# Attention block loop on the tensor engine: value products split into four groups and interleaved with scores, window projections and probability transposes, sharing bank 7

A Trainium2 kernel in raw Bass, reviewed for correctness before it was run.

## The reference

~~~python
import numpy as np
import jax
import jax.numpy as jnp
def _softmax(x, axis=-1):
    return jax.nn.softmax(x, axis=axis)
def _gelu(x):
    return jax.nn.gelu(x, approximate=True)
def _silu(x):
    return jax.nn.silu(x)
def _sigmoid(x):
    return jax.nn.sigmoid(x)
def _layernorm(x, axis=-1, eps=1e-05):
    m = jnp.mean(x, axis=axis, keepdims=True)
    v = jnp.var(x, axis=axis, keepdims=True)
    return (x - m) / jnp.sqrt(v + eps)
def _scatter_add(tgt, idx, src, axis=0):
    return tgt.at[idx].add(src)
def _segment_sum(src, seg, n):
    return jax.ops.segment_sum(src, seg, n)
kernel_name = 'mk_gnn_resnorm_d2_gnn_r16_cf1a6d'
def setup_inputs(seed: int=0):
    np.random.seed(seed)
    _w = jnp.asarray
    def _rec_inputs():
        import jax
        import jax.numpy as jnp
        _gk = jax.random.key(seed)
        x = -0.000202 + 1 * jax.random.normal(jax.random.fold_in(_gk, 1), (6250, 128), jnp.float32)
        src = jax.random.randint(jax.random.fold_in(_gk, 2), (200000,), 0, 6250, jnp.int32)
        dst = jax.random.randint(jax.random.fold_in(_gk, 3), (200000,), 0, 6250, jnp.int32)
        _o = jnp.argsort(dst, stable=True)
        src = src[_o]
        dst = dst[_o]
        edge_type_8 = jax.random.randint(jax.random.fold_in(_gk, 13), (200000,), 0, 8, jnp.int32)
        node_type_4 = jax.random.randint(jax.random.fold_in(_gk, 14), (6250,), 0, 4, jnp.int32)
        return (x, src, dst, edge_type_8, node_type_4)
    x, src, dst, edge_type_8, node_type_4 = _rec_inputs()
    def _L0_gnn_setup():
        import jax, jax.numpy as jnp
        import numpy as np
        N_NODES = 3125
        N_EDGES = 37500
        D = 128
        key = jax.random.key(seed)
        k1, k2, k3, k4, k5 = jax.random.split(key, 5)
        x = jax.random.normal(k1, (N_NODES, D), dtype=jnp.float32)
        W = jax.random.normal(k2, (D, 2 * D), dtype=jnp.float32) * (1.0 / np.sqrt(2 * D))
        b = jax.random.normal(k3, (D,), dtype=jnp.float32) * 0.01
        src = jax.random.randint(k4, (N_EDGES,), 0, N_NODES, dtype=jnp.int32)
        dst = jax.random.randint(k5, (N_EDGES,), 0, N_NODES, dtype=jnp.int32)
        return {'x': x, 'W': W, 'b': b, 'src': src, 'dst': dst}
    _L0_gnn_all = _L0_gnn_setup()
    _L0_gnn_in = {k: v for k, v in _L0_gnn_all.items() if k in ('W', 'b')}
    del _L0_gnn_all
    def _L1_gnn_setup():
        import jax, jax.numpy as jnp
        import numpy as np
        import math
        HIDDEN = 128
        N_NODES = 3125
        N_EDGES = 50000
        N_NTYPES = 4
        N_ETYPES = 8
        def _type_matmul(h, W, types):
            out = jnp.zeros_like(h)
            for t in range(W.shape[0]):
                out = out + jnp.where((types == t)[:, None], h @ W[t], 0.0)
            return out
        def _sparse_softmax(scores, indices, n_segments):
            seg_max = jnp.maximum(jax.ops.segment_max(scores, indices, num_segments=n_segments), -1000000000.0)
            exp_s = jnp.exp(scores - seg_max[indices])
            seg_sum = jax.ops.segment_sum(exp_s, indices, num_segments=n_segments)
            return exp_s / (seg_sum[indices] + 1e-10)
        key = jax.random.key(seed)
        ks = jax.random.split(key, 10)
        x = jax.random.normal(ks[0], (N_NODES, HIDDEN), dtype=jnp.float32)
        edge_index = jax.random.randint(ks[1], (2, N_EDGES), 0, N_NODES, dtype=jnp.int64 if jax.config.read('jax_enable_x64') else jnp.int32)
        edge_type = jax.random.randint(ks[2], (N_EDGES,), 0, N_ETYPES, dtype=jnp.int32)
        node_type = jax.random.randint(ks[3], (N_NODES,), 0, N_NTYPES, dtype=jnp.int32)
        W_Q = jax.random.normal(ks[4], (N_NTYPES, HIDDEN, HIDDEN), dtype=jnp.float32) * 0.02
        W_K = jax.random.normal(ks[5], (N_NTYPES, HIDDEN, HIDDEN), dtype=jnp.float32) * 0.02
        W_V = jax.random.normal(ks[6], (N_NTYPES, HIDDEN, HIDDEN), dtype=jnp.float32) * 0.02
        W_edge = jax.random.normal(ks[7], (N_ETYPES, HIDDEN, HIDDEN), dtype=jnp.float32) * 0.02
        mu = jnp.ones((N_ETYPES,), dtype=jnp.float32)
        return {'x': x, 'edge_index': edge_index, 'edge_type': edge_type, 'node_type': node_type, 'W_Q': W_Q, 'W_K': W_K, 'W_V': W_V, 'W_edge': W_edge, 'mu': mu}
    _L1_gnn_all = _L1_gnn_setup()
    _L1_gnn_in = {k: v for k, v in _L1_gnn_all.items() if k in ('W_Q', 'W_K', 'W_V', 'W_edge', 'mu')}
    del _L1_gnn_all
    return {'x': x, 'src': src, 'dst': dst, 'edge_type_8': edge_type_8, 'node_type_4': node_type_4, 'L0_gnn_W': _L0_gnn_in['W'], 'L0_gnn_b': _L0_gnn_in['b'], 'L1_gnn_W_Q': _L1_gnn_in['W_Q'], 'L1_gnn_W_K': _L1_gnn_in['W_K'], 'L1_gnn_W_V': _L1_gnn_in['W_V'], 'L1_gnn_W_edge': _L1_gnn_in['W_edge'], 'L1_gnn_mu': _L1_gnn_in['mu']}
def reference(x, src, dst, edge_type_8, node_type_4, L0_gnn_W, L0_gnn_b, L1_gnn_W_Q, L1_gnn_W_K, L1_gnn_W_V, L1_gnn_W_edge, L1_gnn_mu):
    import jax
    import jax.numpy as jnp
    def _L0_gnn_ref(x, W, b, src, dst):
        import jax, jax.numpy as jnp
        import numpy as np
        N_NODES = 3125
        N_EDGES = 37500
        D = 128
        N = x.shape[0]
        neigh_sum = jax.ops.segment_sum(x[src], dst, num_segments=N)
        deg = jax.ops.segment_sum(jnp.ones_like(src, dtype=x.dtype), dst, num_segments=N)
        mean = neigh_sum / jnp.maximum(deg, 1.0)[:, None]
        neigh_agg = jnp.where(deg[:, None] > 0, mean, x)
        h = jnp.concatenate([x, neigh_agg], axis=-1)
        return jax.nn.relu(h @ W.T + b)
    def _L1_gnn_ref(x, edge_index, edge_type, node_type, W_Q, W_K, W_V, W_edge, mu):
        import jax, jax.numpy as jnp
        import numpy as np
        import math
        HIDDEN = 128
        N_NODES = 3125
        N_EDGES = 50000
        N_NTYPES = 4
        N_ETYPES = 8
        def _type_matmul(h, W, types):
            out = jnp.zeros_like(h)
            for t in range(W.shape[0]):
                out = out + jnp.where((types == t)[:, None], h @ W[t], 0.0)
            return out
        def _sparse_softmax(scores, indices, n_segments):
            seg_max = jnp.maximum(jax.ops.segment_max(scores, indices, num_segments=n_segments), -1000000000.0)
            exp_s = jnp.exp(scores - seg_max[indices])
            seg_sum = jax.ops.segment_sum(exp_s, indices, num_segments=n_segments)
            return exp_s / (seg_sum[indices] + 1e-10)
        N, d = x.shape
        scale = math.sqrt(d)
        src, dst = (edge_index[0], edge_index[1])
        Q = _type_matmul(x, W_Q, node_type)
        K = _type_matmul(x, W_K, node_type)
        V = _type_matmul(x, W_V, node_type)
        q_dst = Q[dst]
        k_src = K[src]
        k_t = _type_matmul(k_src, W_edge, edge_type)
        scores = jnp.sum(q_dst * k_t, axis=-1) / scale
        scores = scores * mu[edge_type]
        attn = _sparse_softmax(scores, dst, N)
        weighted_v = V[src] * attn[:, None]
        out = jax.ops.segment_sum(weighted_v, dst, num_segments=N)
        return out
    edge_index = jnp.stack([src, dst])
    x = _layernorm(x + _L0_gnn_ref(x, L0_gnn_W, L0_gnn_b, src, dst), axis=-1)
    x = _layernorm(x + _L1_gnn_ref(x, edge_index, edge_type_8, node_type_4, L1_gnn_W_Q, L1_gnn_W_K, L1_gnn_W_V, L1_gnn_W_edge, L1_gnn_mu), axis=-1)
    return x
_drawn_inputs = setup_inputs
def setup_inputs(seed=0):
    import zlib
    import numpy as np
    out = dict(_drawn_inputs(seed))
    spreads = {'L1_gnn_mu': (1.0, 0.6)}
    factors = {'L0_gnn_b': 8.0, 'L1_gnn_W_Q': 8.0, 'L1_gnn_W_K': 8.0, 'L1_gnn_W_edge': 8.0}
    for name, (base, spread) in spreads.items():
        noise = np.random.default_rng([zlib.crc32(name.encode()), seed]).standard_normal(out[name].shape)
        drawn = base * np.exp(spread * noise) if base else spread * noise
        out[name] = jnp.asarray(drawn.astype(out[name].dtype))
    for name, factor in factors.items():
        out[name] = (out[name] * factor).astype(out[name].dtype)
    return out
~~~

## The kernel before

This version passed the check below.

Parts that the change does not touch are left out, as marked.

~~~python
from collections import namedtuple
from contextlib import ExitStack
import concourse.bass as bass
from concourse import mybir
ALU = mybir.AluOpType
ACT = mybir.ActivationFunctionType
AX = mybir.AxisListType.X
F32 = mybir.dt.float32
BF16 = mybir.dt.bfloat16
I32 = mybir.dt.int32
U32 = mybir.dt.uint32
P = 128
RUN = 8
COLS = 2 * RUN
BLOCK = COLS * P
WIN = 64
EDGE = WIN // 2
NW = 7
GCOLS = 18
HALF = 7
PERIOD = 2 * HALF + GCOLS
HOT_RING = 9
BATCH = 3
SLOTS1 = 3
NEG = -2.0 ** 100
FAR_PLACE = 2.0 ** 14
NONE = 1.0e9
LN_EPS = 1e-5
SUM_EPS = 1e-10
Block = namedtuple("Block", "b par u fill")
Tile = namedtuple("Tile", "t k turn")
def gnn_kernel(nc, x, src, dst, etype, ntype, w0, b0, wq, wk, wv, we, mu, out):
    N, D = x.shape
    E = src.shape[0]
    NT = wq.shape[0]
    ET = we.shape[0]
    assert D == P and NT * D == 512 and ET * D == 1024
    TILES = -(-N // P)
    LAST = N - (TILES - 1) * P
    NPAD = TILES * P
    NBLK = -(-E // BLOCK)
    EDGE_COLS = NBLK * COLS
    PAIRS1 = -(-(NPAD + EDGE) // P)
    ROWS1 = PAIRS1 * P
    assert NBLK == NPAD // WIN and NBLK % 2 == 0 and PAIRS1 == TILES + 1
    NCOLS = -(-E // P)
    CBLKS = -(-NCOLS // P)
    CFULL = E // P
    CTAIL = E - CFULL * P
    NAT = CBLKS * P
    NGR = NAT // PERIOD
    SLOTS = GCOLS * NW
    KEYS = TILES * NW
    KEY_W = KEYS + KEYS % 2
    BATCHES = GCOLS // BATCH
    MID = KEYS // 2
    TW = 3 * D + 2
    assert (NCOLS - 1) % PERIOD >= 2 * HALF
    ND = TILES
    RUNS = 3
    AWAY = 1.0e6
    FAR_TILE = 125
    FAR_TILES = N // FAR_TILE
    COPY = 50
    GEN_PAIRS = (TILES + 1) // 2
    FAR_RUNS = NAT // 2
    LOOPS = (TILES - 3) // 2
    assert TILES * PERIOD >= NCOLS and NBLK == 2 * TILES and TILES % 2 == 1 and CFULL // P == CBLKS - 1 and CTAIL > 0
    assert FAR_TILES * FAR_TILE == N and N % COPY == 0 and NPAD + FAR_TILE <= ROWS1 and COPY <= P - EDGE
    SCALE = float(D) ** -0.5
    with ExitStack() as ctx:
        def sb(name, shape, dt=F32):
            return ctx.enter_context(nc.sbuf_tensor(name, shape, dt))
        def sem(name):
            return ctx.enter_context(nc.semaphore(name))
        table = nc.dram_tensor("kv_table", (NPAD * ET, 2 * D), F32, kind="Internal").ap()
        table_rows = table.rearrange("(n e) c -> n (e c)", e=ET)
        x1_dram = nc.dram_tensor("x1_rows", (ROWS1, D), F32, kind="Internal").ap()
        typed_dram = nc.dram_tensor("x1_typed", (D, NT, ROWS1), F32, kind="Internal").ap()
        digit_dram = nc.dram_tensor("digit_rows", (3, NBLK * BLOCK), BF16, kind="Internal").ap()
        part_dram = nc.dram_tensor("x_part_rows", (NPAD, TW), BF16, kind="Internal").ap()
        y_dram = nc.dram_tensor("y_all", (2 * ROWS1, D), F32, kind="Internal").ap()
        SUMS = TILES * TW // 2 + TILES % 2 + HOT_RING * (KEY_W + P) // 2 + 2 * (D + 1) + 4 * P
# ... lines 84 to 91 left out
        digits = sb("digits", [P, 3, NAT], BF16)
        work = sb("work", [P, 2 * NAT + 2 * NT * D])
        ring = sb("ring", [P, 4 * COLS * 2 * D])
        stage = sb("stage", [P, 2], U32)
        identf = sb("identf", [P, P])
# ... lines 97 to 158 left out
        by_type = lambda t: t.rearrange("p (t d) -> p t d", d=D)
        by_window = lambda t: t.rearrange("p (t w) -> p t w", w=WIN)
        keep = SLOTS1 * COLS * 2 * D
        ring_part, ring_high = parts(ring, [0], keep), parts(ring, [keep + NT * D], 4 * COLS * 2 * D)
        wq_s = by_type(ring[:, keep:keep + NT * D])
        wk_s, wv_s = (by_type(ring_part(NT * D)) for _ in range(2))
        we_s = by_type(ring_part(ET * D))
        w0T = by_type(ring_part(2 * D))
# ... lines 167 to 196 left out
        ntype_rows = [work[:, 2 * NAT + k * P:2 * NAT + (k + 1) * P].bitcast(I32) for k in range(2)]
        x1_typedT = by_type(work[:, 2 * NAT + NT * D:2 * NAT + 2 * NT * D])
        later_part = parts(sums, [0], SUMS)
        slot_flat = [ring[:, u * COLS * 2 * D:(u + 1) * COLS * 2 * D] for u in range(SLOTS1)]
        kv_ring = [t.rearrange("p (j c) -> p j c", c=2 * D) for t in slot_flat]
        prob = later_part(COLS * P).rearrange("p (j w) -> p j w", w=P)
        moves = [later_part(BLOCK // 2).bitcast(BF16) for _ in range(2)]
        state = later_part(D + 1)
        rows = later_part(D + 1)
        x1_rows = [later_part(D) for _ in range(2)]
        y_rows = [later_part(D) for _ in range(2)]
        typed_rows = [by_window(later_part(NT * WIN)) for _ in range(2)]
        far_typed = by_type(later_part(NT * D))
        far_part = parts(prob.rearrange("p j w -> p (j w)"), [0], COLS * P)
        far_rows = far_part(4 * D).rearrange("p (j c) -> p j c", c=2 * D)
        far_away, far_probT = (far_part(2 * P).rearrange("p (j n) -> p j n", n=P) for _ in range(2))
# ... lines 213 to 218 left out
        quads = [ctx.enter_context(nc.psum_tensor(f"banks{i}", [P, 4, 512], F32)) for i in range(2)]
# ... lines 220 to 222 left out
        L = {n: sem("loaded_" + n) for n in ("src", "dst", "etype", "w0", "weights", "small")}
# ... lines 224 to 299 left out
        keysT_ready = sem("keysT_ready")
        score_ps = sem("score_ps")
        largest_ready = sem("largest_ready")
        max_ready = sem("max_ready")
# ... lines 304 to 306 left out
        probT_ps = sem("probT_ps")
        prob_copied = sem("prob_copied")
        values_ps = sem("values_ps")
        state_ready = sem("state_ready")
        rows_ready = sem("rows_ready")
# ... lines 312 to 370 left out
        CONSTS = 13
        key_j = check_a.bitcast(I32)[:, 0:KEY_W]
        PAIRS = [-(-(TILES - v) // 2) for v in range(2)]
        FILLS0 = -(-NBLK // SLOTS1)
        TABLES = 13
        KEY_BANK = (4, 5, 4, 5)
        PROB_BANK = (6, 4, 5, 6)
        DIGIT_OPS = 9
        DIGIT_STEP = 4
# ... lines 380 to 392 left out
        FRONT_BANK = {TILES - 1: 0, TILES - 2: 4}
# ... lines 394 to 415 left out
        def _(sp):
# ... lines 417 to 425 left out
            sp.dma_start(bias_b[:, :], b0.rearrange("(a d) -> a d", a=1).broadcast_to([P, D])).then_inc(L["weights"], 16)
            for w_s, w in ((wq_s, wq), (wk_s, wk), (wv_s, wv), (we_s, we)):
                sp.dma_start(w_s, w.rearrange("t i o -> i t o")).then_inc(L["weights"], 16)
            sp.wait_ge(pads_ready, 3)
# ... lines 430 to 434 left out
            for at, end in ((0, EDGE), (tail, ROWS1)):
                sp.dma_start(typed_dram[:, :, at:end], zeros[:, 0:end - at].unsqueeze(1).broadcast_to([P, NT, end - at])
                             ).then_inc(pads_stored, 16)
            sp.dma_start(x1_dram[0:EDGE, :], zeros[0:EDGE, :]).then_inc(pads_stored, 16)
# ... lines 439 to 518 left out
            def load_typed(w):
                sp.dma_start(typed_rows[w % 2], typed_dram[:, :, w * WIN:(w + 1) * WIN]).then_inc(typed_loaded[w % 2], 16)
            def load_rows(i, k, s):
                sp.dma_start(x1_rows[k], x1_dram[bass.ds(i * P, P), :]).then_inc(s, 16)
# ... lines 523 to 538 left out
            for b in range(NBLK):
                sp.wait_ge(score_ps, b + 1)
                if b + 3 <= NBLK:
                    load_typed(b + 3)
# ... lines 543 to 562 left out
        def _(pool):
# ... lines 564 to 639 left out
            for b in range(NBLK):
                if b >= SLOTS1:
                    pool.wait_ge(values_ps, b - SLOTS1 + 1)
                for j in range(min(COLS, NCOLS - b * COLS)):
                    gather(b % SLOTS1, j, key_idx[:, b * COLS + j:b * COLS + j + 1])
        @block.tensor
        def _(pe):
# ... lines 647 to 649 left out
            pe.wait_ge(inside_ready, 1)
            pe.matmul(bank[1][:, 0:1], onesf[:, :], plan[:, 0:1], start=True, stop=True).then_inc(inside_ps, 1)
            pe.sem_inc(pick_ps, HOT_RING)
            pe.sem_inc(slots_ps, 2)
            def tables():
# ... lines 655 to 660 left out
                pe.matmul(bank[3][0:SLOTS, 2 * P:2 * P + NGR], of_slot[:, :],
                          spread_base[:, :, :].rearrange("p b c -> p (b c)"), start=True, stop=True).then_inc(tab_ps, 1)
            def wait_hot(n, q):
                pe.wait_ge(hot_ready, n * BATCHES + (q + 2 * BATCHES + 1))
            def pick(n, c):
# ... lines 666 to 668 left out
                pe.matmul(bank[c % 2][:, 0:KEYS], hot_low[:, c % HOT_RING, :], hot_key[:, c % HOT_RING, 0:KEYS],
                          start=True, stop=True).then_inc(pick_ps, 1)
            def slot_sum(i, h):
                if h == 0:
                    pe.wait_ge(picked_ready, i * GCOLS + (GCOLS + 2))
                    if i == 0:
                        pe.wait_ge(slots_vec, 3)
                mm = pe.matmul(bank[2 + i % 2][0:SLOTS, 0:3 * D + 1], picked[:, i % 2, h, 0:SLOTS], x_parts[:, h, 0:3 * D + 1],
                               start=(h == 0), stop=(h == TILES - 1))
                if h == TILES - 1:
                    mm.then_inc(slots_ps, 1)
            def wait_nodes(i):
                pe.wait_ge(acc_added, added(i) if i > 0 else 1)
            def node_sum(i):
# ... lines 683 to 686 left out
                for o in range(2):
                    mm = pe.matmul(bank[7][:, o * (D + 1):(o + 1) * (D + 1)], slot_hot[i % 2][0:SLOTS, o * P:(o + 1) * P],
                                   slot_rows[i % 2][0:SLOTS, :], start=True, stop=True)
                mm.then_inc(nodes_ps, 1)
            def run_sum(i, h):
                k = 2 * i + h
# ... lines 693 to 696 left out
                for j in range(HALF):
                    mm = pe.matmul(bank[4][:, 0:3 * D + 1], belongs[h][:, j, :], near[k % RUNS][:, j, 0:3 * D + 1],
                                   start=(h == 0 and j == 0), stop=(h == 1 and j == HALF - 1))
                mm.then_inc(runs_ps, 1)
            def transpose_x(tile):
                pe.wait_ge(x_loaded[tile.k], (tile.turn + 1) * 16)
# ... lines 703 to 714 left out
            def first_product(tile):
# ... lines 716 to 718 left out
                at = front(tile)[:, 2 * P:3 * P]
                pe.matmul(at, xT, w0T[:, 0, :], start=True, stop=False)
                pe.matmul(at, meanT, w0T[:, 1, :], start=False, stop=True).then_inc(h_ps, 1)
            def wait_low_copied(tile):
                pe.wait_ge(kw_low, tile.t + 1)
# ... lines 724 to 730 left out
            def project_keys(tile, sums):
                pe.wait_ge(typedT_ready, tile.t + 1)
                if tile.t >= TILES - 3:
                    pe.wait_ge(acc_added, sums)
                    wait_high_copied(tile)
                for t in range(NT):
                    mm = pe.matmul(bank[7][:, 0:P], wk_s[:, t, :], x1_typedT[:, t, :], start=(t == 0), stop=(t == NT - 1))
                mm.then_inc(k_ps, 1)
            def project_values(tile):
                for t in range(NT):
                    mm = pe.matmul(bank[5][:, 0:P], x1_typedT[:, t, :], wv_s[:, t, :], start=(t == 0), stop=(t == NT - 1))
                mm.then_inc(v_ps, 1)
            def low_keys(tile):
                pe.wait_ge(kT_ready, tile.t + 1)
                if tile.t == 0:
                    pe.wait_ge(weights_ready, ET)
                pe.matmul(bank[6], kT, we_s[:, 0:4, :], start=True, stop=True).then_inc(low_ps, 1)
            def high_keys(tile):
                pe.matmul(bank[7], kT, we_s[:, 4:8, :], start=True, stop=True).then_inc(high_ps, 1)
            PICK_AT = [-(-c * TILES // GCOLS) for c in range(GCOLS)]
            RUN_AT = (2, 23)
            HOT_AT = [PICK_AT[q * BATCH] - 1 for q in range(1, BATCHES)]
            def l0(i, late, early):
                for h in range(TILES):
                    if i + 1 < ND and h in PICK_AT:
                        pick(i + 1, PICK_AT.index(h))
                    if h == RUN_AT[0]:
                        run_sum(i, 0)
                    if h == 6 and i > 0:
                        node_sum(i - 1)
                    if late:
                        if h == 9:
                            transpose_typed(late)
                        if h == 16:
                            project_keys(late, added(i))
                        if h == 18:
                            project_values(late)
                        if h == 27:
                            low_keys(late)
                        if h == 30:
                            high_keys(late)
                    if h == RUN_AT[1]:
                        run_sum(i, 1)
                    if early:
                        if h == 30:
                            transpose_x(early)
                        if h == 36:
                            transpose_mean(early)
                        if h == 42:
                            first_product(early)
                    if i > 0 and h == 1:
                        pe.wait_ge(runs_vec, 3 * i)
                    if i > 0 and h == 4:
                        wait_nodes(i - 1)
                    if i >= 4 and h == 5:
                        pe.wait_ge(kw_high, i - 2)
                    if late and h == 7:
                        wait_low_copied(late)
                    if late and h == 13:
                        pe.wait_ge(acc_added, added(i))
                    if late and h == 14:
                        wait_high_copied(late)
                    if h == 20:
                        pe.wait_ge(belongs_ready, 2 * i + 2)
                    if early and h == 29:
                        pe.wait_ge(v_spread, early.t + 1)
                    if early and h == 34:
                        wait_mean(early)
                    if i + 1 < ND and h in HOT_AT:
                        wait_hot(i + 1, HOT_AT.index(h) + 1)
                    if i + 1 < ND and h == 44:
                        pe.wait_ge(slots_vec, 3 * i + 6)
                    if i + 1 < ND and h == 46:
                        pe.wait_ge(belongs_ready, 2 * i + 3)
                    if i + 2 < ND and h == TILES - 1:
                        wait_hot(i + 2, 0)
                    slot_sum(i, h)
            def finish_and_begin(old, new):
                transpose_typed(old)
                transpose_mean(new)
                project_keys(old, added(ND))
                project_values(old)
                first_product(new)
                low_keys(old)
                high_keys(old)
            def late_part(tile):
                transpose_typed(tile)
                project_keys(tile, added(ND))
                project_values(tile)
                low_keys(tile)
                high_keys(tile)
            tables()
            cols, pairs = general_start(pe)
            pe.wait_ge(tab_copied, TABLES)
            pe.wait_ge(L["w0"], 16)
            for k in range(2):
                tr = pe.transpose(bank[6][:, k * P:(k + 1) * P], w0_s[:, k * D:(k + 1) * D], identf[:, :])
            tr.then_inc(w0_ps, 1)
            for c in range(GCOLS):
                pick(0, c)
            with pe.Fori(0, cols) as c:
                gate(pe, gen_loaded, c * 16 + 16)
                with pe.Fori(0, pairs) as t:
                    gate(pe, gen_hot_ready, c * GEN_PAIRS + t + 1)
                    for o in range(2):
                        mm = pe.matmul(bank[4][:, o * (D + 1):(o + 1) * (D + 1)], gen_hot[:, o * P:(o + 1) * P],
                                       gen_rows[:, :], start=True, stop=True)
                    mm.then_inc(gen_ps, 1)
            pe.wait_ge(x_low, 2 * (TILES // 7))
            sweep(l0)
            transpose_x(tile(TILES - 2))
            node_sum(ND - 1)
            finish_and_begin(tile(TILES - 3), tile(TILES - 2))
            transpose_x(tile(TILES - 1))
            finish_and_begin(tile(TILES - 2), tile(TILES - 1))
            late_part(tile(TILES - 1))
            pe.wait_ge(keys_nat, 1)
            pe.wait_ge(picked_ready, ND * GCOLS + 2)
            pe.wait_ge(slots_vec, ND * 3 + 6)
            for b in range(CBLKS):
                tr = pe.transpose(bank[b // 4][:, b % 4 * P:b % 4 * P + P], key_f[:, b * P:(b + 1) * P], identf[:, :])
                if b % 4 == 3 or b == CBLKS - 1:
                    tr.then_inc(keys_ps, 1)
            def mask(k):
                pe.wait_ge(moves_loaded[k.par], 16 * (k.b // 2 + 1))
                for q in range(4):
                    pe.matmul(bank[q], places[:, :], moves[k.par][0:4, q * 512:(q + 1) * 512], start=True, stop=False,
                              skip_group_check=True)
            def score(k):
                for g in range(4):
                    if g == 0:
                        pe.wait_ge(queries_ready, k.b + 2)
                    elif g == 1 and k.b + 2 <= NBLK:
                        wait_window(k.b + 2)
                    elif g >= 2:
                        pe.wait_ge(keysT_ready, k.b * 4 + g + 1)
                    mm = pe.matmul(bank[g], queries[:, :], keysT[:, g, :], start=False, stop=True, skip_group_check=True)
                mm.then_inc(score_ps, 1)
            def transpose_keys(k, half):
                for g in range(2 * half, 2 * half + 2):
                    if g % 2 == 0:
                        rows_of = min(RUN, NCOLS - k.b * COLS - half * RUN)
                        if half == 1 and k.b > 0:
                            pe.wait_ge(prob_copied, k.b * 4 - 1)
                        pe.wait_ge(l1_rows[2 * k.u + half], (k.fill * RUN + rows_of) * 16)
                    for j in range(4):
                        tr = pe.transpose(bank[KEY_BANK[g]][:, j * P:(j + 1) * P], kv_ring[k.u][:, g * 4 + j, 0:D],
                                          identf[:, :])
                    tr.then_inc(keysT_ps, 1)
            def transpose_prob(k, ahead):
                for g in range(4):
                    if g == 0:
                        pe.wait_ge(prob_ready, k.b + 1)
                    elif g < 3 and ahead:
                        pe.wait_ge(keysT_ready, (k.b + 1) * 4 + g)
                    elif g == 3:
                        pe.wait_ge(prob_copied, k.b * 4 + 1)
                    for j in range(4):
                        at = (g * 4 + j) * P
                        tr = pe.transpose(bank[PROB_BANK[g]][:, j * P:(j + 1) * P], probT[:, at:at + P], identf[:, :])
                    tr.then_inc(probT_ps, 1)
            def wait_prob(k):
                pe.wait_ge(prob_copied, k.b * 4 + 4)
            def values(k):
                for j in range(COLS):
                    mm = pe.matmul(bank[7][:, 0:D], prob[:, j, :], kv_ring[k.u][:, j, D:2 * D],
                                   start=(j == 0), stop=(j == COLS - 1))
                mm.then_inc(values_ps, 1)
            def wait_window(w):
                pe.wait_ge(typed_loaded[w % 2], 16 * (w // 2 + 1))
            def project_window(w):
                at = (2 + w % 2) * WIN
                for t in range(NT):
                    mm = pe.matmul(bank[7][:, at:at + WIN], wq_s[:, t, :], typed_rows[w % 2][:, t, :], start=(t == 0),
                                   stop=(t == NT - 1))
                mm.then_inc(queries_ps, 1)
            def far_begin(i):
                gate(pe, far_loaded, i * 32 + 32)
                for t in range(NT):
                    mm = pe.matmul(bank[7][:, P:2 * P], wq_s[:, t, :], far_typed[:, t, :], start=(t == 0), stop=(t == NT - 1))
                mm.then_inc(far_q_ps, 1)
                gate(pe, far_q_ready, i + 1)
            def far(it, c):
                gate(pe, far_gathered, it * 32 + 32)
                for j in range(2):
                    tr = pe.transpose(bank[4][:, j * P:(j + 1) * P], far_rows[:, j, 0:D], identf[:, :])
                tr.then_inc(far_keys_ps, 1)
                gate(pe, far_hot_ready, it + 1)
                for j in range(2):
                    pe.matmul(bank[5 + j][:, 0:P], far_away[:, j, :], far_neg[:, :], start=True, stop=False,
                              skip_group_check=True)
                gate(pe, far_keys_ready, it + 1)
                for j in range(2):
                    mm = pe.matmul(bank[5 + j][:, 0:P], far_q, far_kT[:, j * P:(j + 1) * P], start=False, stop=True,
                                   skip_group_check=True)
                mm.then_inc(far_score_ps, 1)
                gate(pe, far_prob_ready, it + 1)
                for j in range(2):
                    tr = pe.transpose(bank[4][:, (2 + j) * P:(3 + j) * P], far_prob[:, j * P:(j + 1) * P], identf[:, :])
                tr.then_inc(far_probT_ps, 1)
                gate(pe, far_probT_ready, it + 1)
                for j in range(2):
                    mm = pe.matmul(bank[7][:, 0:D], far_probT[:, j, :], far_rows[:, j, D:2 * D], start=(j == 0), stop=(j == 1))
                mm.then_inc(far_values_ps, 1)
            pe.wait_ge(far_init, 1)
            far_sweep(pe, far_begin, far, lambda i: None)
            pe.wait_ge(keys_ready, 4)
            pe.wait_ge(places_ready, 2)
            pe.wait_ge(l1_init, 1)
            pe.wait_ge(far_over, 1)
            for w in range(2):
                wait_window(w)
                project_window(w)
            transpose_keys(blk(0), 0)
            for n in range(NBLK + 1):
                old, new, older = blk(n), blk(n + 1), blk(n - 1)
                if old:
                    if n == 0:
                        pe.wait_ge(keysT_ready, 2)
                    transpose_keys(old, 1)
                    mask(old)
                    score(old)
                if older:
                    wait_prob(older)
                if old and n + 2 <= NBLK:
                    project_window(n + 2)
                if older:
                    values(older)
                if new:
                    transpose_keys(new, 0)
                if old:
                    transpose_prob(old, 1 if new else 0)
        @block.scalar
        def _(act):
            for c in range(2):
                load_nat(act, c)
            def split(c, at, s):
                act.activation(x_parts[:, 7 * c:7 * c + 7, at:at + D], x_nat[:, 7 * c:7 * c + 7, :], ACT.Copy).then_inc(s, 1)
            last = TILES // 7
            for c in range(last + 1):
                if c < last:
                    act.wait_ge(x_part_loaded[c], 16 if c < last - 1 else 32)
                    split(c, 0, x_high)
                if c > 0:
                    act.wait_ge(x_rest, 2 * c - 1)
                    split(c - 1, D + 1, x_low)
                    act.wait_ge(x_rest, 2 * c)
                    split(c - 1, 2 * D + 1, x_low)
            act.wait_ge(consts_ready, CONSTS)
            act.wait_ge(x_low, 2 * last)
            act.activation(acc_flat, zeros[:, 0:1].broadcast_to([P, (TILES + 1) * (D + 1)]), ACT.Copy).then_inc(acc_ready, 1)
            act.sem_inc(picked_ready, 2)
            act.sem_inc(kw_high, 1)
            def tables():
                act.wait_ge(tab_ps, 1)
                for b in range(CBLKS // 4):
                    at = slice(b * 512, (b + 1) * 512)
                    act.activation(by_period(col_keys[:, 0, at])[:, :, 2 * HALF:], by_period(bank[b])[:, :, 2 * HALF:], ACT.Copy
                                   ).then_inc(tab_copied, 1)
                    act.activation(by_period(col_ids[:, at].bitcast(I32))[:, :, 0:2 * HALF], by_period(bank[b])[:, :, 0:2 * HALF],
                                   ACT.Copy).then_inc(tab_copied, 1)
                    act.activation(col_keys[:, 1, at], bank[4 + b], ACT.Copy).then_inc(tab_copied, 1)
            def take(n, c, par):
                act.wait_ge(pick_ps, n * GCOLS + (HOT_RING + c + 1))
                act.activation(picked[:, par, :, c * NW:(c + 1) * NW],
                               bank[c % 2][:, 0:KEYS].rearrange("p (h w) -> p h w", w=NW), ACT.Copy).then_inc(picked_ready, 1)
            def copy_x(tile):
                act.wait_ge(xT_ps, tile.t + 1)
                act.activation(xT, front(tile)[:, 0:P], ACT.Copy).then_inc(xT_copied, 1)
            def copy_mean(tile):
                act.wait_ge(meanT_ps, tile.t + 1)
                act.activation(meanT, front(tile)[:, P:2 * P], ACT.Copy).then_inc(meanT_copied, 1)
            def deviation(tile):
                act.wait_ge(var_ready, tile.t + 1)
                act.activation(rstd[:, :], aggr[:, 1:2], ACT.Sqrt, bias=eps_col[:, 0:1]).then_inc(std_ready, 1)
            def copy_key(tile):
                act.wait_ge(k_ps, tile.t + 1)
                act.activation(kT, bank[7][:, 0:P], ACT.Copy).then_inc(kT_ready, 1)
            def copy_projected(tile):
                act.wait_ge(v_ps, tile.t + 1)
                wait_row(act, tile)
                act.activation(kv_of(tile)[:, :, D:2 * D], bank[5][:, 0:P].unsqueeze(1).broadcast_to([P, ET, D]), ACT.Copy
                               ).then_inc(v_spread, 1)
            def copy_high(tile):
                act.wait_ge(high_ps, tile.t + 1)
                act.activation(kv_of(tile)[:, 4:8, 0:D], by_type(bank[7]), ACT.Copy).then_inc(kw_high, 1)
            def l0(i, late, early):
                for c in range(GCOLS):
                    if i + 1 < ND:
                        if c == 0:
                            act.wait_ge(slots_ps, i + 2)
                        take(i + 1, c, (i + 1) % 2)
                    if late and c == 5:
                        copy_key(late)
                    if late and c == 7:
                        copy_projected(late)
                    if late and c == 11:
                        copy_high(late)
                    if early and c == 11:
                        copy_x(early)
                    if early and c == 13:
                        copy_mean(early)
                    if early and c == 16:
                        deviation(early)
            def late_part(tile):
                copy_key(tile)
                copy_projected(tile)
                copy_high(tile)
            act.sem_inc(v_spread, 1)
            def finish_and_begin(old, new):
                copy_mean(new)
                copy_key(old)
                copy_projected(old)
                deviation(new)
                copy_high(old)
            tables()
            act.wait_ge(w0_ps, 1)
            act.activation(w0T[:, :, :], by_type(bank[6][:, 0:2 * P]), ACT.Copy).then_inc(w0_ready, 1)
            for c in range(GCOLS):
                take(0, c, 0)
            sweep(l0)
            copy_x(tile(TILES - 2))
            finish_and_begin(tile(TILES - 3), tile(TILES - 2))
            copy_x(tile(TILES - 1))
            finish_and_begin(tile(TILES - 2), tile(TILES - 1))
            late_part(tile(TILES - 1))
            for q in range(4):
                act.wait_ge(keys_ps, q + 1)
                at = slice(q * 512, min(NAT, (q + 1) * 512))
                act.activation(key_idx[:, at].bitcast(I32), bank[q][:, 0:at.stop - at.start], ACT.Copy).then_inc(keys_ready, 1)
            def exponent(k):
                act.wait_ge(max_ready, k.b + 1)
                act.activation(probT, scores, ACT.Exp, bias=negmax[:, k.par:k.par + 1],
                               accum_out=part_sum[:, k.par:k.par + 1]).then_inc(prob_ready, 1)
                act.activation(corr[:, k.par:k.par + 1], floor2[:, k.par, 1:2], ACT.Exp, scale=-1.0,
                               bias=negmax[:, k.par:k.par + 1]).then_inc(corr_ready, 1)
            def copy_keys(k, half):
                for g in range(2 * half, 2 * half + 2):
# ... lines 1069 to 1090 left out
            for n in range(NBLK + 1):
                old, new, older = blk(n), blk(n + 1), blk(n - 1)
                if old:
                    copy_keys(old, 1)
                    exponent(old)
                if new:
                    copy_keys(new, 0)
                if older and older.b % 2 == 1:
                    y_deviation(older.b // 2)
            y_deviation(PAIRS1 - 1)
        @block.vector
        def _(dve):
# ... lines 1103 to 1140 left out
            setup(dve.tensor_scalar(col_i[:, :], col_i[:, :], 4, None, ALU.arith_shift_right))
            dve.tensor_scalar(block_low[:, :], col_i[:, :], float(WIN), -float(EDGE), ALU.mult, ALU.add)
            dve.wait_ge(places_ps, 1)
            dve.tensor_copy(places[:, :], bank[3][0:4, 0:P]).then_inc(places_ready, 1)
# ... lines 1145 to 1252 left out
            TV = 7
# ... lines 1254 to 1280 left out
            def by_types(tile):
                dve.wait_ge(x1T_ps, tile.t + 1)
                dve.wait_ge(types_loaded[tile.k], (tile.turn + 1) * 16)
                if tile.t > 0:
                    dve.wait_ge(v_ps, tile.t)
                    dve.wait_ge(typed_stored, 16 * tile.t)
                for t in range(NT):
                    ins = dve.scalar_tensor_tensor(x1_typedT[:, t, :], ntype_rows[tile.k], float(t), bank[6][:, 0:P],
                                                   ALU.is_equal, ALU.mult)
# ... lines 1290 to 1294 left out
            def digit_op(k):
                dve.wait_ge(*((digit_vec, k) if k else (keys_nat, 1)))
                X, Y, Z = (digits[:, i, :] for i in range(3))
# ... lines 1298 to 1401 left out
            for half in range(2):
                ps = slice(half * WIN, half * WIN + WIN)
                dve.memset(resets[ps, half, 0:1], NONE)
                dve.memset(resets[ps, half, 1:2], 2 * NONE)
# ... lines 1406 to 1409 left out
            def maximum(k):
                dve.wait_ge(score_ps, k.b + 1)
                dve.reduce_max(largest[:, :], scores, AX).then_inc(largest_ready, 1)
                dve.wait_ge(largest_ready, k.b + 1)
# ... lines 1414 to 1420 left out
            def update(k):
# ... lines 1422 to 1424 left out
                dve.scalar_tensor_tensor(state[:, D:D + 1], state[:, D:D + 1], corr[:, at], part_sum[:, at], ALU.mult, ALU.add)
                dve.wait_ge(values_ps, k.b + 1)
                dve.scalar_tensor_tensor(state[:, 0:D], state[:, 0:D], corr[:, at], bank[7][:, 0:D], ALU.mult, ALU.add
                                         ).then_inc(state_ready, 1)
                dve.wait_ge(state_ready, k.b + 2)
            def copy_queries(w):
                dve.wait_ge(queries_ps, max(w + 1, 2))
                at = (2 + w % 2) * WIN
                dve.tensor_copy(queries[:, w % 2 * WIN:(w % 2 + 1) * WIN], bank[7][:, at:at + WIN]).then_inc(queries_ready, 1)
            def keep_rows(half, n):
                ps = slice(half * WIN, half * WIN + WIN)
                dve.tensor_copy(rows[ps, :], state[ps, :]).then_inc(rows_ready, 1)
            def y_link(n, ins, k):
# ... lines 1438 to 1453 left out
            def copy_prob(k):
                for g in range(4):
                    dve.wait_ge(probT_ps, k.b * 4 + g + 1)
                    dve.tensor_copy(prob[:, g * 4:(g + 1) * 4, :].rearrange("p a b -> p (a b)"), bank[PROB_BANK[g]]
                                    ).then_inc(prob_copied, 1)
            def far(it, c):
                dve.tensor_scalar(far_dst, dst_n[:, bass.ds(c * 2, 2)], far_off, None, ALU.add).then_inc(far_vec, 1)
# ... lines 1461 to 1499 left out
            for n in range(NBLK + 1):
                old, new, older = blk(n), blk(n + 1), blk(n - 1)
                if old:
                    maximum(old)
                if older:
                    update(older)
                    keep_rows(older.par, older.b)
                if n + 2 <= NBLK:
                    copy_queries(n + 2)
                if new:
                    next_floor(old, n % 2)
                pair = older.b // 2 if older and older.par else None
                if pair is not None:
                    finish(pair, older.b + 1, pair % 2, x1_loaded[pair % 2], 16 * (pair // 2 + 1))
                if old:
                    copy_prob(old)
                if pair is not None:
                    if pair == 2:
                        dve.wait_ge(first_stored, 16)
# ... lines 1519 to 1523 left out
_INS = ["x", "src", "dst", "edge_type_8", "node_type_4", "L0_gnn_W", "L0_gnn_b", "L1_gnn_W_Q", "L1_gnn_W_K",
        "L1_gnn_W_V", "L1_gnn_W_edge", "L1_gnn_mu"]
def kernel(**inputs):
# ... lines 1527 to 1532 left out
    for name in _INS:
        a = _np.ascontiguousarray(inputs[name])
        arrays[f"in_{name}_dram"] = a
        args.append(nc.dram_tensor(f"in_{name}_dram", a.shape, _mybir.dt.from_np(a.dtype), kind="ExternalInput").ap())
    args.append(nc.dram_tensor("out_0_dram", inputs["x"].shape, _mybir.dt.float32, kind="ExternalOutput").ap())
# ... lines 1538 to 1541 left out
~~~

## The change

The value product of a block is split into four groups of four columns, so each group can start once its quarter of `prob` has been copied rather than after all four copies. Groups 0 and 1 run at the end of the block's own trip. Groups 2 and 3 fill gaps in the next trip, around the second half of the scores and the query projection. The value sum now stays open in bank 7 across the query projection, so that projection omits its start flag whenever a sum is open and relies on the written-bits that the sum's first matmul cleared.

~~~diff
--- before.py
+++ after.py
@@ -855,18 +855,19 @@
                 pe.wait_ge(moves_loaded[k.par], 16 * (k.b // 2 + 1))
                 for q in range(4):
                     pe.matmul(bank[q], places[:, :], moves[k.par][0:4, q * 512:(q + 1) * 512], start=True, stop=False,
                               skip_group_check=True)
-            def score(k):
-                for g in range(4):
+            def score(k, groups):
+                for g in groups:
                     if g == 0:
                         pe.wait_ge(queries_ready, k.b + 2)
                     elif g == 1 and k.b + 2 <= NBLK:
                         wait_window(k.b + 2)
                     elif g >= 2:
                         pe.wait_ge(keysT_ready, k.b * 4 + g + 1)
                     mm = pe.matmul(bank[g], queries[:, :], keysT[:, g, :], start=False, stop=True, skip_group_check=True)
-                mm.then_inc(score_ps, 1)
+                if g == 3:
+                    mm.then_inc(score_ps, 1)
             def transpose_keys(k, half):
                 for g in range(2 * half, 2 * half + 2):
                     if g % 2 == 0:
                         rows_of = min(RUN, NCOLS - k.b * COLS - half * RUN)
@@ -888,22 +889,22 @@
                     for j in range(4):
                         at = (g * 4 + j) * P
                         tr = pe.transpose(bank[PROB_BANK[g]][:, j * P:(j + 1) * P], probT[:, at:at + P], identf[:, :])
                     tr.then_inc(probT_ps, 1)
-            def wait_prob(k):
-                pe.wait_ge(prob_copied, k.b * 4 + 4)
-            def values(k):
-                for j in range(COLS):
+            def values(k, g):
+                pe.wait_ge(prob_copied, k.b * 4 + g + 1)
+                for j in range(g * 4, g * 4 + 4):
                     mm = pe.matmul(bank[7][:, 0:D], prob[:, j, :], kv_ring[k.u][:, j, D:2 * D],
-                                   start=(j == 0), stop=(j == COLS - 1))
-                mm.then_inc(values_ps, 1)
+                                   start=(j == 0), stop=(j == COLS - 1), skip_group_check=True)
+                if g == 3:
+                    mm.then_inc(values_ps, 1)
             def wait_window(w):
                 pe.wait_ge(typed_loaded[w % 2], 16 * (w // 2 + 1))
-            def project_window(w):
+            def project_window(w, alone):
                 at = (2 + w % 2) * WIN
                 for t in range(NT):
-                    mm = pe.matmul(bank[7][:, at:at + WIN], wq_s[:, t, :], typed_rows[w % 2][:, t, :], start=(t == 0),
-                                   stop=(t == NT - 1))
+                    mm = pe.matmul(bank[7][:, at:at + WIN], wq_s[:, t, :], typed_rows[w % 2][:, t, :],
+                                   start=(alone and t == 0), stop=(t == NT - 1), skip_group_check=True)
                 mm.then_inc(queries_ps, 1)
             def far_begin(i):
                 gate(pe, far_loaded, i * 32 + 32)
                 for t in range(NT):
@@ -939,28 +940,32 @@
             pe.wait_ge(l1_init, 1)
             pe.wait_ge(far_over, 1)
             for w in range(2):
                 wait_window(w)
-                project_window(w)
+                project_window(w, True)
             transpose_keys(blk(0), 0)
             for n in range(NBLK + 1):
                 old, new, older = blk(n), blk(n + 1), blk(n - 1)
                 if old:
                     if n == 0:
                         pe.wait_ge(keysT_ready, 2)
                     transpose_keys(old, 1)
                     mask(old)
-                    score(old)
+                    score(old, (0, 1))
                 if older:
-                    wait_prob(older)
+                    values(older, 2)
+                if old:
+                    score(old, (2, 3))
                 if old and n + 2 <= NBLK:
-                    project_window(n + 2)
+                    project_window(n + 2, not older)
                 if older:
-                    values(older)
+                    values(older, 3)
                 if new:
                     transpose_keys(new, 0)
                 if old:
                     transpose_prob(old, 1 if new else 0)
+                    values(old, 0)
+                    values(old, 1)
         @block.scalar
         def _(act):
             for c in range(2):
                 load_nat(act, c)
~~~

## The check

The check is the build for the chip, then a run in the instruction-level simulator with its race detector on. The run must end, and the outputs must be finite and agree with the reference within bounds. The ways it can end:

A. it passes
B. a data race: two accesses to the same memory (SBUF, PSUM or DRAM) that nothing orders, a PSUM bank conflict among them
C. a semaphore race: a wait that different increments can meet, or an increment or clear that is not ordered with a wait and can change what the wait sees
D. deadlock or hang: instructions wait on each other for ever, whether the build finds the cycle, the simulator stops, or the run times out
E. NaN or inf turns up in an output or on the way
F. wrong values: finite, but they differ from the reference by more than the check allows
G. a read of memory that was never written or still holds another tile's data, or an access out of bounds
H. the build refuses the kernel: no space, an operand or instruction that the hardware rules do not allow, or a check of the builder such as low-precision accumulation
I. the chip stops the program with an error

## The review, before the run

**Bank 7 written-bits (riskiest).** Value sums use columns 0:128. Windows use 128:192 or 192:256, from `at = (2 + w % 2) * WIN`. The sum for block n now opens at the end of trip n and closes in trip n+1, with `project_window(n + 3, not older)` between.
- By the Trainium skill's PSUM page, a start matmul clears the bits of the whole 2 KiB bank on the quadrants it writes and keeps the data. A matmul without start overwrites where the bit is clear and adds where it is set.
- `values(n, 0)` starts at j = 0 over all 128 partitions, which clears the window columns. In trip n+1 the first of the four projection matmuls overwrites and the other three add.
- No start lands in bank 7 while a sum is open. `alone` is true only for windows 0 and 1 and for trip 0, where `older` is None. A `Block` tuple is truthy, so `not older` is False from trip 1. Transposes go to banks 4, 5 and 6, and masks to 0–3.
- Each window follows a fresh clear, because `values(n, 0)` runs once per trip.

**Bank 7, tensor engine against vector engine.** The new early writer is `values(n, 0)`, which waits for `prob_copied >= 4n+1`.
- The vector engine's order in trip n is `maximum`, `update(n-1)`, `copy_queries(n+2)`, then `copy_prob(n)`. Both bank 7 reads therefore precede the increment that releases the write.
- This relies on in-order completion on the vector engine. The old code already relied on it: the first instruction of `update` has no increment and is covered by the `state_ready` of the second.
- `update(n)` waits `values_ps >= n+1`, raised only after group 3. The projection of trip n+1 precedes group 3, so both are finished when the reads start. The next write is `values(n+1, 0)`, again behind `copy_prob`.
- In trip 0, `copy_queries(2)` waits `queries_ps >= 3` and also precedes `copy_prob(0)`.

**`prob` and `kv_ring`.**
- Group g reads columns 4g..4g+3 after `prob_copied >= 4b+g+1`; one engine increments it, in order.
- `copy_prob(n+1)` overwrites only after `update(n)` has seen `values_ps >= n+1`.
- Both halves' `l1_rows` waits run in `transpose_keys` before `values(n, 0)`.
- The gathers' slot release still waits on `values_ps`, one increment per block.

**The removed `wait_prob`.**
- It also kept `transpose_prob(n+1)` from overwriting bank 6 before copy 3 of block n. `values(older, 3)` waits for the same 4n+4 and comes earlier in that trip.
- Banks 4 and 5 keep their `prob_copied >= 4b-1` wait in `transpose_keys`.
- `transpose_keys(new, 0)` still follows the score waits for groups 2 and 3.

**Split score.** The increment is under `if g == 3`, so only the (2, 3) call raises `score_ps`, once per block. Waits for queries and the typed window stay in the first call. `load_typed(b + 3)` after `score_ps >= b+1` still follows the projection of window b+1, which shares its buffer.

**Deadlock.** At the end of trip n the tensor engine waits for copies 0 and 1.
- Copy 0 was already awaited by group 3 of `transpose_prob`. Copy 1 needs only `probT_ps >= 4n+2`, issued earlier.
- `update(n-1)` and `copy_queries(n+2)` need work that was issued earlier in trip n.
- The last trip, n = NBLK, runs groups 2 and 3 only, bringing `values_ps` to NBLK. Projections cover windows 0..NBLK.

**Numerics and build.** Column order j = 0..15 is unchanged. The interleaved matmuls carry `skip_group_check=True`, as mask and score already did. No shape or allocation changes.

The place deserving least trust is `project_window` without start. It depends on the bank-wide clear by `values(n, 0)`, and the sequence supplies that clear on every trip.

Chances: A 88%, B 4%, C 1%, D 2%, E 1%, F 2%, G 0.5%, H 1%, I 0.5%.
Forecast: A

## The result

The version passed the check. It also gave the right result on a Trainium2 chip.

## An earlier try

An earlier version of this change failed with a data race:

~~~text
PsumBankConflict: PSUM bank conflict (core 0): DVE READ(banks1) and the earlier PE WRITE(banks1) both use PSUM bank 7, partitions 0-31, and nothing orders them: the earlier instruction is PE instruction #4958 and engine DVE is only synchronized with PE instructions through #4954. Two engines may not access one 2048-byte PSUM bank within the same 32-partition quadrant at the same time, reads included and whether or not their bytes overlap (here partitions 0-127 on PE and 0-127 on DVE): the bank is one single-ported RAM per partition and the hardware does not arbitrate. On trn2 the NEFF runs to completion and NRT reports TRAINIUM_NC_ERROR_TYPE_PSUM_COLLISION (NRT_EXEC_COMPLETED_WITH_ERR, code 1004), a colliding read can return corrupted data and a colliding Activation or DVE write is mostly dropped; measured for every pairing of a PE write, an Activation read or write and a DVE read or write in one block, clean across quadrants and across banks. Order the two with a semaphore wait, or put them on different banks. (neuron-cc's scheduler fences such pairs, in a pass concourse does not run; Tile serializes the accesses to each PSUM bank.)
[cut]
~~~

From that version to this one:

~~~diff
--- before.py
+++ after.py
@@ -893,23 +893,23 @@
             def values(k, g):
                 pe.wait_ge(prob_copied, k.b * 4 + g + 1)
                 for j in range(g * 4, g * 4 + 4):
                     mm = pe.matmul(bank[7][:, 0:D], prob[:, j, :], kv_ring[k.u][:, j, D:2 * D],
                                    start=(j == 0), stop=(j == COLS - 1), skip_group_check=True)
                 if g == 3:
                     mm.then_inc(values_ps, 1)
             def wait_window(w):
                 pe.wait_ge(typed_loaded[w % 2], 16 * (w // 2 + 1))
-            def project_window(w):
+            def project_window(w, alone):
                 at = (2 + w % 2) * WIN
                 for t in range(NT):
-                    mm = pe.matmul(bank[7][:, at:at + WIN], wq_s[:, t, :], typed_rows[w % 2][:, t, :], start=(t == 0),
-                                   stop=(t == NT - 1))
+                    mm = pe.matmul(bank[7][:, at:at + WIN], wq_s[:, t, :], typed_rows[w % 2][:, t, :],
+                                   start=(alone and t == 0), stop=(t == NT - 1), skip_group_check=True)
                 mm.then_inc(queries_ps, 1)
             def far_begin(i):
                 gate(pe, far_loaded, i * 32 + 32)
                 for t in range(NT):
                     mm = pe.matmul(bank[7][:, P:2 * P], wq_s[:, t, :], far_typed[:, t, :], start=(t == 0), stop=(t == NT - 1))
                 mm.then_inc(far_q_ps, 1)
                 gate(pe, far_q_ready, i + 1)
             def far(it, c):
                 gate(pe, far_gathered, it * 32 + 32)
@@ -935,36 +935,36 @@
                 mm.then_inc(far_values_ps, 1)
             pe.wait_ge(far_init, 1)
             far_sweep(pe, far_begin, far, lambda i: None)
             pe.wait_ge(keys_ready, 4)
             pe.wait_ge(places_ready, 2)
             pe.wait_ge(l1_init, 1)
             pe.wait_ge(far_over, 1)
             for w in range(2):
                 wait_window(w)
-                project_window(w)
+                project_window(w, True)
             transpose_keys(blk(0), 0)
             for n in range(NBLK + 1):
                 old, new, older = blk(n), blk(n + 1), blk(n - 1)
                 if old:
                     if n == 0:
                         pe.wait_ge(keysT_ready, 2)
                     transpose_keys(old, 1)
                     mask(old)
                     score(old, (0, 1))
                 if older:
                     values(older, 2)
                 if old:
                     score(old, (2, 3))
+                if old and n + 2 <= NBLK:
+                    project_window(n + 2, not older)
                 if older:
                     values(older, 3)
-                if old and n + 2 <= NBLK:
-                    project_window(n + 2)
                 if new:
                     transpose_keys(new, 0)
                 if old:
                     transpose_prob(old, 1 if new else 0)
                     values(old, 0)
                     values(old, 1)
         @block.scalar
         def _(act):
             for c in range(2):
~~~

## Which parts matter

Each of these was run through the same check:

- the change without its part at lines 868 to 868 (from `mm.then_inc(score_ps, 1)`) of the kernel before: failed with a data race ("PsumBankConflict: PSUM bank conflict (core 0): DVE READ(banks0) and the earlier PE WRITE(banks0) both use PSUM bank 2, partitions 0-31, and nothing orders them: the earlier instruction is PE instruction #4893 and engine DVE is only synchronized with PE instructions through #4892. Two engines may not access one 2048-byte PSUM bank within the same 32-partition quadrant at the same time, reads included and whether or not their bytes overlap (here partitions 0-127 on PE and 0-127 on DVE): the bank is one single-ported RAM per partition and the hardware does ")

## Why

**Release order in bank 7.** The vector engine reads the value sum in `update` after `dve.wait_ge(values_ps, k.b + 1)`. As `update` waits for no other tensor-engine increment, that one must sit on the last tensor-engine write to bank 7 of its stretch, or on a later matmul or transpose.

In trip n the new order is `values(older, 2)`, `project_window(n + 2, not older)`, `values(older, 3)`. Only group 3 carries `mm.then_inc(values_ps, 1)`. When `update(n-1)` and then `copy_queries(n + 2)` read the bank, the projection and the sum are both behind that increment.

The earlier try shows the slip. It called `project_window(n + 2)` after `values(older, 3)`, so `values_ps` released the vector engine while projection matmuls for the same bank still followed. The tool reports a DVE read of bank 7 against PE instruction #4958, with DVE synchronized only through #4954. That gap of four fits the NT = 4 projection matmuls after the releasing one (`NT * D == 512`, D = 128). The columns differ, but the message says overlap of bytes does not matter.

**The next write to bank 7.** After group 3 the tensor engine next writes the bank in `values(old, 0)`. Its first act is `pe.wait_ge(prob_copied, k.b * 4 + g + 1)`. The vector engine runs `update(n-1)` and `copy_queries(n + 2)` before `copy_prob(n)`, which raises that count. The read in `update` is also closed by `dve.wait_ge(state_ready, k.b + 2)`. In the lines printed, the read in `copy_queries` is covered only by the vector engine's own order ahead of `copy_prob`.

**Written-bits.** Moving the projection ahead of group 3 places it inside an open sum. The Trainium skill's page on PSUM says a start matmul clears the bits of the whole bank on the quadrants it writes and keeps the data. A start in the projection would clear the bits of columns 0:128, and j = 12 would then overwrite the sum of j = 0..11. That would give finite wrong values (not run).

The kernel uses `start=(alone and t == 0)` with `alone = not older`. The start at j = 0 of `values(old, 0)` in the trip before has already cleared the bits of the window columns. The first projection matmul overwrites there, and the other three add.

The earlier try still had `start=(t == 0)`, which did no harm to its sum because group 3 came first. The order and the flag had to change together.

**Split score.** `maximum` waits `score_ps >= k.b + 1` and reads `scores`, whose groups lie in banks 0–3. The line `if g == 3:` keeps one increment per block. With the old unconditional increment the run failed: a DVE read of bank 2 against PE #4893, with DVE synchronized through #4892. In trip 0, `score(old, (0, 1))` would already raise the count to 1, which is what `maximum` of block 0 awaits, and group 2 in bank 2 follows with no value group between. The adjacent numbers fit that trip.

**Buffers.** Group g reads columns 4g to 4g+3 of `prob` after copy g. The next block's copies follow `update`, which waits for group 3. The wait in `values(older, 3)` is the same count, 4b+4, as the removed `wait_prob`, so bank 6 stays protected before the next `transpose_prob`.

**Not settled.** No run isolates the start flag, the `skip_group_check=True` additions, or a missing per-group `prob_copied` wait. The instruction numbers are matched to trips by fit.

## On a chip

The version also gave the right result on a Trainium2 chip, so a simulator pass is not the only evidence here. One good run would not by itself prove the bank 7 ordering; that rests on the waits and the vector engine's order in the code, which the race detector accepted. Nothing shown compares the speed of the two versions.

## The review in hindsight

The forecast was right. Two steps decided it. One is "The projection of trip n+1 precedes group 3, so both are finished when the reads start", which is exactly the order the earlier try lacked. The other is "The increment is under `if g == 3`", whose absence failed in the run with that part left out. The bit argument was also worked trip by trip, down to the clear that `values(n, 0)` supplies.

One argument is thinner than it reads, which did not change the outcome. For bank 7 on the vector side the review says "The old code already relied on it: the first instruction of `update` has no increment". That is true of in-order completion in general. The instruction touches `state[:, D:D + 1]`, not bank 7, so it does not show that the old code relied on that order for the bank.

For the read in `copy_queries(n + 2)` the old tensor-engine code had an explicit wait before its next bank 7 write: `score` of the following block waits `queries_ready >= k.b + 2`. The new `values(old, 0)` comes before that wait and, in the lines printed, leans on `prob_copied` alone. For this bank that reliance is new. It holds because `copy_queries` stands ahead of `copy_prob` on an in-order engine. The review named the new early writer and the reliance, but not that the reliance is new for bank 7.

The review ranked the start flag as least trusted. The runs shown failed on release order instead, which the review had also checked.

## What to carry to other kernels

When work is interleaved in one PSUM bank, find the last increment that another engine waits for before it reads the bank, and check that no write to the bank in the same 32-partition quadrants follows it before that engine is waited for; disjoint columns do not help. When a loop is split into several calls, check that its increment still fires once per unit that the waiter counts, and on the unit's last part. When a matmul group moves inside another open group of the same bank, recheck its start flag, because a start clears the whole bank's written-bits on the quadrants it writes.
